# A change to a kernel

A Trainium2 kernel in raw Bass. Each change is traced through the code before it is run; then its result is given, and at the end why.

## The inputs

From the reference program:

~~~python
kernel_name = 'mk_seq_postln_d2_jaxref_r8_95e276'
~~~

The reference program's inputs, by name, type and shape:

~~~text
L0_attn_x: float32 [4, 512, 128]
L0_attn_ln_g: float32 [128]
L0_attn_ln_b: float32 [128]
L0_attn_W_h: float32 [128, 512]
L0_attn_b_h: float32 [512]
L0_attn_W_qk: float32 [128, 128]
L0_attn_b_qk: float32 [128]
L0_attn_os_gamma: float32 [4, 128]
L0_attn_os_beta: float32 [4, 128]
L0_attn_rel_emb: float32 [32, 1]
L0_attn_W_out: float32 [256, 128]
L0_attn_b_out: float32 [128]
L0_ffn_Wg: float32 [128, 8]
L0_ffn_We: float32 [8, 128, 128]
L1_attn_w_qkv: float32 [384, 128]
L1_attn_wq_map: float32 [8, 8]
L1_attn_bq_map: float32 [8]
L1_attn_wk_map: float32 [8, 8]
L1_attn_bk_map: float32 [8]
L1_attn_w_out: float32 [128, 128]
L1_ffn_bn_gamma: float32 [128]
L1_ffn_bn_beta: float32 [128]
L1_ffn_w_q: float32 [2048, 128]
L1_ffn_keys_p: float32 [8, 32, 2, 128]
L1_ffn_down: float32 [8192, 128]
L1_ffn_up: float32 [8192, 128]
~~~

## The kernel

This version passes the check below. Parts that the changes do not touch are left out, as marked.

~~~python
from contextlib import ExitStack
import numpy as np
import concourse.bass as bass
from concourse import mybir
ALU = mybir.AluOpType
ACT = mybir.ActivationFunctionType
X = mybir.AxisListType.X
F32 = mybir.dt.float32
F16 = mybir.dt.float16
U32 = mybir.dt.uint32
P = 128
EPS = 1e-5
MASKED = -1e30
WEIGHT_SCALE = 4096.0
class Sem:
    def __init__(self, handle, per=1, start=0):
        self.h, self.per, self.start, self.seen = handle, per, start, 0
    def at(self, b, k):
        return b * self.per + (k + self.start)
def wait(eng, s, b, k=None):
    eng.wait_ge(s.h, s.at(b, s.per if k is None else k))
def wait_last(eng, s, b):
    assert s.start
    eng.wait_ge(s.h, s.at(b, 0))
class Shared:
    pass
def bucket_of(rel, buckets=32, max_dist=128):
    nb = buckets // 2
    n, exact = abs(rel), nb // 2
    if n < exact:
        return n + (nb if rel < 0 else 0)
    large = np.log(np.float32(n) / np.float32(exact)) / np.float32(np.log(max_dist / exact)) * np.float32(nb - exact)
    return min(exact + int(large), nb - 1) + (nb if rel < 0 else 0)
def bucket_runs(group):
    row = [bucket_of(m - (group - 1)) for m in range(2 * group - 1)]
    runs, i = [], 0
    while i < len(row):
        j = i + 1
        step = row[j] - row[i] if j < len(row) and row[j] - row[i] in (0, 1) else 0
        while j < len(row) and row[j] - row[j - 1] == step:
            j += 1
        runs.append((i, j - i, row[i], step))
        i = j
    return runs
def build(nc, x, ln_g, ln_b, W_h, b_h, W_qk, b_qk, os_gamma, os_beta, rel_emb, W_out, b_out, Wg, We,
          w_qkv, wq_map, bq_map, wk_map, bk_map, w_out, bn_gamma, bn_beta, w_q, keys_p, down, up, out):
    B, N, D = x.shape
    HID = W_h.shape[1] // 2
    EC = HID // P
    GROUP = 32
    T = N // P
    E = Wg.shape[1]
    HEADS, HD = D // wq_map.shape[0], wq_map.shape[0]
    QUADS = HEADS // 4
    NH, NK, _, KD = keys_p.shape
    K = 8
    SETS = 2 * NH
    EH = NK * NK // P
    PAIRS = T // 2
    ctx = ExitStack()
    with ctx:
        def sb(name, shape, dt=F32):
            return ctx.enter_context(nc.sbuf_tensor(name, shape, dt))
        def sem(name, per=1):
            s = Sem(ctx.enter_context(nc.semaphore(name)), per)
            return s
        bank = [ctx.enter_context(nc.psum_tensor(f"bank{i}", [P, 512], F32)) for i in range(8)]
        ident = sb("ident", [P, P])
# ... lines 69 to 73 left out
        same_quad = sb("same_quad", [P, 4])
# ... lines 75 to 87 left out
        map_bias = sb("map_bias", [P, 2, HD])
        wcomb = sb("wcomb", [P, 3 * P])
        wout1, wout1_t = sb("wout1", [P, P]), sb("wout1_t", [P, P])
# ... lines 91 to 98 left out
        rel_row = nc.dram_tensor("rel_row", [2 * GROUP], F32, kind="Internal").ap()
# ... lines 100 to 105 left out
        def load(eng, group, dst, src):
            load_count[group] = load_count.get(group, 0) + 1
            eng.dma_start(dst, src, allow_slow_non_contiguous=True).then_inc(loaded[group].h, 16)
        def arrived(eng, group):
            eng.wait_ge(loaded[group].h, 16 * load_count[group])
        def col(v):
            return v.rearrange("(p a) -> p a", a=1)
        def rows(v, n=P):
            return bass.AP(v.tensor, v.offset, [[0, n]] + [list(s) for s in v.ap])
        def bc(ap, shape):
            return ap.broadcast_to(shape)
        setup_sb = ExitStack()
        wqn = setup_sb.enter_context(nc.sbuf_tensor("wqn", [P, SETS, P], F32))
        keysn = setup_sb.enter_context(nc.sbuf_tensor("keysn", [P, 2, 2, KD], F32))
        keys_t = setup_sb.enter_context(nc.sbuf_tensor("keys_t", [P, 2, 2, P], F32))
        downn = setup_sb.enter_context(nc.sbuf_tensor("downn", [P, EH, P], F32))
        iota_u = setup_sb.enter_context(nc.sbuf_tensor("iota_u", [P, P], F32))
        with nc.Block() as block:
# ... lines 124 to 195 left out
            def _(dve):
# ... lines 197 to 205 left out
                for i in range(2):
# ... lines 207 to 258 left out
        shared = Shared()
        shared.B, shared.D, shared.E, shared.EC, shared.EH, shared.GROUP = B, D, E, EC, EH, GROUP
        shared.HD, shared.HEADS, shared.HID, shared.K, shared.N, shared.NH = HD, HEADS, HID, K, N, NH
        shared.NK, shared.PAIRS, shared.QUADS, shared.SETS, shared.T, shared.arrived = NK, PAIRS, QUADS, SETS, T, arrived
        shared.b_col, shared.bank, shared.bc, shared.bet, shared.bh_gate, shared.bh_v = b_col, bank, bc, bet, bh_gate, bh_v
        shared.bias_t, shared.bn_b, shared.bn_g, shared.bn_mv, shared.bn_raw, shared.bn_scale = bias_t, bn_b, bn_g, bn_mv, bn_raw, bn_scale
        shared.bout, shared.bqk_col, shared.causal, shared.down_t, shared.dset, shared.g_col = bout, bqk_col, causal, down_t, dset, g_col
        shared.gam, shared.ident, shared.iota_e, shared.iota_hi, shared.iota_k, shared.iota_lo = gam, ident, iota_e, iota_hi, iota_k, iota_lo
        shared.keysim, shared.map_bias, shared.minus_half, shared.out, shared.same_quad, shared.upw = keysim, map_bias, minus_half, out, same_quad, upw
        shared.wcomb, shared.we, shared.wg, shared.wh, shared.wout0, shared.wout1_t = wcomb, we, wg, wh, wout0, wout1_t
        shared.wqk, shared.x3, shared.x3t, shared.x_in, shared.xall = wqk, x3, x3t, x_in, xall
        layers_loop(nc, shared)
        peer_loop(nc, shared)
def wait_apart(eng, spare, s, value):
    eng.wait_ge(s.h, value)
    eng.sem_inc(spare, 1)
# ... lines 275 to 280 left out
        ins = nc.vector.bn_aggr(mv[:, u, :], stats[:, u, :])
# ... lines 282 to 290 left out
def layers_loop(nc, v):
    B, N, D, T, E, EC, HID = v.B, v.N, v.D, v.T, v.E, v.EC, v.HID
    HEADS, HD, QUADS, GROUP = v.HEADS, v.HD, v.QUADS, v.GROUP
    bank, ident, bc, arrived = v.bank, v.ident, v.bc, v.arrived
    VW = HD + 1
    ctx = ExitStack()
    with ctx:
        def sb(name, shape, dt=F32):
            return ctx.enter_context(nc.sbuf_tensor(name, shape, dt))
        primed = []
        def sem(name, per=1, start=0):
            s = Sem(ctx.enter_context(nc.semaphore(name)), per, start)
            if start:
                primed.append(s)
            return s
        xres = sb("xres", [P, T, P])
        xh = sb("xh", [P, T, P])
# ... lines 308 to 318 left out
        x1 = sb("x1", [P, T, P])
# ... lines 320 to 324 left out
        wexp = sb("wexp", [P, T, E])
        z2 = sb("z2", [P, T, P])
        x2 = sb("x2", [P, T, P])
        x2t = sb("x2t", [P, N])
        pm = sb("pm", [P, 2 * HEADS, HD])
        pmax, pmin = sb("pmax", [P, 2 * HEADS]), sb("pmin", [P, 2 * HEADS])
        pe_in = sb("pe_in", [P, 2 * HEADS, 2, HD])
        psum_, prec = sb("psum_", [P, 2 * HEADS, 2]), sb("prec", [P, 2 * HEADS, 2])
        feat = sb("feat", [P, 2, HEADS, 32])
        vaug = sb("vaug", [P, HEADS, VW])
        qf_t, kf_t = sb("qf_t", [P, QUADS, P]), sb("kf_t", [P, QUADS, P])
        amask = sb("amask", [P, HEADS, P])
        state = sb("state", [P, 2, QUADS, 4, VW])
        state_new = sb("state_new", [P, QUADS, 4, VW])
        den = sb("den", [P, HEADS])
        y, yt = sb("y", [P, P]), sb("yt", [P, P])
        z3, x3b = sb("z3", [P, T, P]), sb("x3b", [P, T, P])
# ... lines 342 to 353 left out
        y_mm, y_used, x2_ok = sem("y_mm", T), sem("y_used", T), sem("x2_ok", T)
        x2t_mm, x2t_ok = sem("x2t_mm", 1), sem("x2t_ok", 1)
        qkv_mm, pm_ok, v_ok, spread_ok, fexp_ok, feat_ok = (sem("qkv_mm", T), sem("pm_ok", T), sem("v_ok", T),
                                                            sem("spread_ok", T), sem("fexp_ok", T), sem("feat_ok", T))
        ft_mm, qft_ok, kft_ok = sem("ft_mm", T), sem("qft_ok", T), sem("kft_ok", T)
        a_mm, amask_ok, num_mm, st_mm = sem("a_mm", T), sem("amask_ok", T), sem("num_mm", T), sem("st_mm", T - 1)
        st_ok, yv_ok, yt_mm, yt_ok = sem("st_ok", T - 1), sem("yv_ok", T), sem("yt_mm", T), sem("yt_ok", T)
        z3_mm, z3_ok, x3_ok, x3t_mm, x3t_ok = (sem("z3_mm", T), sem("z3_ok", T, 1), sem("x3_ok", T), sem("x3t_mm", 1),
                                               sem("x3t_ok", 1))
        bn_ok, x3_kept = sem("bn_ok", 1, 1), sem("x3_kept", 1, 1)
        var_ok, rstd_ok = sem("var_ok", 4), sem("rstd_ok", 4)
        spare = sem("spare").h
        own = sem("dve_own", 0)
        own.per = OWN_LAYERS
        pool_own = sem("pool_own", 2)
        with nc.Block() as block:
            @block.gpsimd
            def _(pool):
# ... lines 372 to 376 left out
                def inverse_root(b, k):
                    wait(pool, var_ok, b, k)
                    nc.gpsimd.tensor_tensor(rstd[:], rstd[:], bc(v.minus_half[:].unsqueeze(1), [P, T, 1]), ALU.pow)\
                        .then_inc(rstd_ok.h, 1)
                with pool.Fori(0, B) as b:
# ... lines 382 to 391 left out
                    for h in (1, 3):
                        nc.gpsimd.tensor_scalar(heads_t[:, h, :], qk_t[:], v.gam[:, h:h + 1], v.bet[:, h:h + 1],
                                                ALU.mult, ALU.add).then_inc(lin_ok.h, 1)
                    for k in (2, 3, 4):
                        inverse_root(b, k)
                    wait_apart(pool, spare, x3_ok, x3_ok.at(b, T))
                    nc.gpsimd.tensor_copy(v.x3[:, bass.ds(b * T, T), :], x3b[:]).then_inc(x3_kept.h, 1)
            @block.scalar
            def _(act):
                act.wait_ge(pads.h, 1)
                arrived(act, "l0")
                with act.Fori(0, B) as b:
# ... lines 404 to 429 left out
                    for u in range(T):
                        wait(act, pm_ok, b, u + 1)
                        if u:
                            wait(act, num_mm, b, u)
                        nc.scalar.copy(vaug[:, :, 0:HD],
                                       bank[0][:, 2 * P:3 * P].rearrange("p (h d) -> p h d", d=HD))\
                            .then_inc(v_ok.h, 1)
                        wait(act, spread_ok, b, u + 1)
                        nc.scalar.activation(pe_in[:], pe_in[:], ACT.Exp).then_inc(fexp_ok.h, 1)
                        wait(act, ft_mm, b, u + 1)
                        if u:
                            wait(act, num_mm, b, u)
                        nc.scalar.copy(qf_t[:].rearrange("p c t -> p (c t)"), bank[2][:]).then_inc(qft_ok.h, 1)
                        nc.scalar.copy(kf_t[:].rearrange("p c t -> p (c t)"), bank[3][:]).then_inc(kft_ok.h, 1)
                        wait(act, yt_mm, b, u + 1)
                        if u:
                            wait(act, z3_mm, b, u)
                        nc.scalar.copy(yt[:], bank[1][:, 288:288 + P]).then_inc(yt_ok.h, 1)
# ... lines 448 to 450 left out
            def _(dve):
                def step(ins, plain=False):
                    ins.then_inc(own.h, 1)
                    own.seen += 1
                    if plain:
                        wait_apart(dve, spare, own, own.at(bb, own.seen))
                    else:
                        dve.wait_ge(own.h, own.at(bb, own.seen))
                def norm(src, dst, done):
                    layer_norm(nc, dve, spare, bb, own, stats, mv, rstd, src, dst, T, var_ok, rstd_ok, done)
# ... lines 461 to 463 left out
                with dve.Fori(0, B) as b:
# ... lines 465 to 523 left out
                    for u in range(T):
                        wait(dve, y_mm, b, u + 1)
                        for e in range(E):
                            src = bank[(2, 6)[u % 2] + e // 4][:, P * (e % 4):P * (e % 4) + P]
                            ins = nc.vector.scalar_tensor_tensor(z2[:, u, :], src, wexp[:, u, e:e + 1],
                                                                 (z2 if e else x1)[:, u, :], ALU.mult, ALU.add)
                            if e < E - 1:
                                step(ins)
                        ins.then_inc(y_used.h, 1)
                    wait(dve, y_used, b)
                    norm(lambda u: z2[:, u, :], lambda u: x2[:, u, :], x2_ok)
                    for u in range(T):
                        wait(dve, qkv_mm, b, u + 1)
                        nc.vector.tensor_tensor(
                            pm[:].rearrange("p (i h) d -> p i h d", i=2),
                            bank[0][:, 0:2 * P].rearrange("p (i h d) -> p i h d", i=2, d=HD),
                            bc(v.map_bias[:].unsqueeze(2), [P, 2, HEADS, HD]), ALU.add).then_inc(pm_ok.h, 1)
                        wait(dve, pm_ok, b, u + 1)
                        nc.vector.tensor_reduce(pmax[:], pm[:], X, ALU.max)
                        step(nc.vector.tensor_reduce(pmin[:], pm[:], X, ALU.min))
                        nc.vector.tensor_tensor(pe_in[:, :, 0, :], pm[:], bc(pmax[:].unsqueeze(2), [P, 2 * HEADS, HD]),
                                                ALU.subtract)
                        nc.vector.tensor_tensor(pe_in[:, :, 1, :], bc(pmin[:].unsqueeze(2), [P, 2 * HEADS, HD]), pm[:],
                                                ALU.subtract).then_inc(spread_ok.h, 1)
                        wait(dve, fexp_ok, b, u + 1)
                        step(nc.vector.tensor_reduce(psum_[:], pe_in[:], X, ALU.add))
                        step(nc.vector.reciprocal(prec[:], psum_[:]))
                        if u:
                            if u < T:
                                wait(dve, st_mm, b, u)
                            wait(dve, ft_mm, b, u)
                        nc.vector.tensor_tensor(feat[:].rearrange("p i h (s f) -> p (i h) s f", s=4)[:, :, 0:2, :],
                                                pe_in[:], bc(prec[:].unsqueeze(3), [P, 2 * HEADS, 2, HD]), ALU.mult)\
                            .then_inc(feat_ok.h, 1)
                        if u < T - 1:
                            wait(dve, st_mm, b, u + 1)
                            fresh = bank[1][:, 144:288].rearrange("p (c g f) -> p c g f", c=QUADS, g=4)
                            keep = bc(v.same_quad[:].unsqueeze(1).unsqueeze(3), [P, QUADS, 4, VW])
                            if u == 0:
                                nc.vector.tensor_tensor(state[:, 1], fresh, keep, ALU.mult).then_inc(st_ok.h, 1)
                            else:
                                step(nc.vector.tensor_tensor(state_new[:], fresh, keep, ALU.mult))
                                nc.vector.tensor_tensor(state[:, (u + 1) % 2], state[:, u % 2], state_new[:], ALU.add)\
                                    .then_inc(st_ok.h, 1)
                        wait(dve, a_mm, b, u + 1)
                        for g in range(4):
                            ins = nc.vector.tensor_tensor(
                                amask[:].rearrange("p (c g) t -> p g c t", g=4)[:, g],
                                bank[4 + g][:].rearrange("p (c t) -> p c t", c=QUADS),
                                bc(v.causal[:].unsqueeze(1), [P, QUADS, P]), ALU.mult)
                        ins.then_inc(amask_ok.h, 1)
                        wait(dve, num_mm, b, u + 1)
                        nd = bank[1][:, 0:HEADS * VW].rearrange("p (h f) -> p h f", f=VW)
                        step(nc.vector.tensor_scalar(den[:], nd[:, :, HD], 1e-6, None, ALU.max))
                        step(nc.vector.reciprocal(den[:], den[:]))
                        nc.vector.tensor_tensor(y[:].rearrange("p (h d) -> p h d", d=HD), nd[:, :, 0:HD],
                                                bc(den[:].unsqueeze(2), [P, HEADS, HD]), ALU.mult)\
                            .then_inc(yv_ok.h, 1)
                        wait(dve, z3_mm, b, u + 1)
                        nc.vector.tensor_tensor(z3[:, u, :], x2[:, u, :], bank[0][:, 3 * P:4 * P], ALU.add)\
                            .then_inc(z3_ok.h, 1)
# ... lines 585 to 592 left out
            def _(pe):
# ... lines 594 to 596 left out
                with pe.Fori(0, B) as b:
# ... lines 598 to 667 left out
                    for u in range(T):
                        if u:
                            wait(pe, z3_ok, b, u)
                        nc.tensor.matmul(bank[0][:, 0:3 * P], x2t[:, P * u:P * u + P], v.wcomb[:],
                                         start=True, stop=True).then_inc(qkv_mm.h, 1)
                        wait(pe, feat_ok, b, u + 1)
                        if u:
                            wait(pe, kft_ok, b, u)
                        for i in range(2):
                            for c in range(QUADS):
                                ins = nc.tensor.transpose(
                                    bank[2 + i][:, P * c:P * c + P],
                                    feat[:, i, 4 * c:4 * c + 4, :].rearrange("p h f -> p (h f)"), ident[:])
                        ins.then_inc(ft_mm.h, 1)
                        wait(pe, v_ok, b, u + 1)
                        if u < T - 1:
                            for c in range(QUADS):
                                ins = nc.tensor.matmul(bank[1][:, 144 + 36 * c:144 + 36 * c + 36],
                                                       feat[:, 1, 4 * c:4 * c + 4, :].rearrange("p h f -> p (h f)"),
                                                       vaug[:, 4 * c:4 * c + 4, :].rearrange("p h f -> p (h f)"),
                                                       start=True, stop=True)
                            ins.then_inc(st_mm.h, 1)
                        wait(pe, qft_ok, b, u + 1)
                        wait(pe, kft_ok, b, u + 1)
                        if u:
                            wait(pe, amask_ok, b, u)
                        for c in range(QUADS):
                            for g in range(4):
                                r = slice(32 * g, 32 * g + 32)
                                ins = nc.tensor.matmul(bank[4 + g][:, P * c:P * c + P], kf_t[r, c, :], qf_t[r, c, :],
                                                       start=True, stop=True)
                        ins.then_inc(a_mm.h, 1)
                        wait(pe, amask_ok, b, u + 1)
                        if u < T - 1:
                            wait(pe, st_ok, b, u + 1)
                        first = True
                        if u:
                            for c in range(QUADS):
                                nc.tensor.matmul(bank[1][:, 36 * c:36 * c + 36], qf_t[:, c, :],
                                                 state[:, u % 2, c].rearrange("p g f -> p (g f)"),
                                                 start=first, stop=False, skip_group_check=True)
                                first = False
                        for h in range(HEADS):
                            ins = nc.tensor.matmul(bank[1][:, VW * h:VW * h + VW], amask[:, h, :], vaug[:, h, :],
# ... lines 712 to 714 left out
                        wait(pe, yv_ok, b, u + 1)
                        nc.tensor.transpose(bank[1][:, 288:288 + P], y[:], ident[:]).then_inc(yt_mm.h, 1)
                        wait(pe, yt_ok, b, u + 1)
                        nc.tensor.matmul(bank[0][:, 3 * P:4 * P], yt[:], v.wout1_t[:], start=True, stop=True)\
                            .then_inc(z3_mm.h, 1)
# ... lines 720 to 724 left out
OWN_LAYERS = 84
OWN_PEER = 37
def peer_loop(nc, v):
    B, N, T, NH, NK, K, SETS, EH, PAIRS = v.B, v.N, v.T, v.NH, v.NK, v.K, v.SETS, v.EH, v.PAIRS
    bank, ident, bc, arrived = v.bank, v.ident, v.bc, v.arrived
    HK = NH * K
    LB = 512 // (2 * EH)
    QB = P // LB
    ctx = ExitStack()
    with ctx:
        def sb(name, shape, dt=F32):
            return ctx.enter_context(nc.sbuf_tensor(name, shape, dt))
        primed = []
        def sem(name, per=1, start=0):
            s = Sem(ctx.enter_context(nc.semaphore(name)), per, start)
            if start:
                primed.append(s)
            return s
# ... lines 743 to 774 left out
        spare = sem("spare4").h
        own = sem("dve_own4", OWN_PEER)
        with nc.Block() as block:
            @block.sync
            def _(sp):
                with sp.Fori(0, B) as b:
                    wait(sp, o4_ok, b)
                    sp.dma_start(v.out[bass.ds(b, 1), :, :].rearrange("a (t p) d -> p (a t) d", p=P), o4[:])\
                        .then_inc(stored.h, 16)
                sp.wait_ge(stored.h, stored.start + 16 * B)
# ... lines 785 to 832 left out
                def step(ins, plain=False):
                    ins.then_inc(own.h, 1)
                    own.seen += 1
                    if plain:
                        wait_apart(dve, spare, own, own.at(bb, own.seen))
                    else:
                        dve.wait_ge(own.h, own.at(bb, own.seen))
# ... lines 840 to 850 left out
                    def first_choice(u):
                        wait_apart(dve, spare, ksim_ok, ksim_ok.at(b, u + 1))
                        for s in range(SETS):
                            ins = nc.vector.max(side[:, u, s, :], keysims[:, u, s, :])
                        step(ins, True)
                        for s in range(SETS):
                            ins = nc.vector.max_index(side_i[:, u, s, :], side[:, u, s, :], keysims[:, u, s, :])
                        ins.then_inc(side_ok.h, 1)
# ... lines 859 to 915 left out
                    def residual(p):
                        wait(dve, out_mm, b, 2 * p + 2)
                        for u in (2 * p, 2 * p + 1):
                            nc.vector.tensor_tensor(z4[:, u, :], bank[p][:, P * (u % 2):P * (u % 2) + P],
                                                    v.x3[:, bass.ds(b * T + u, 1), :].rearrange("p a d -> p (a d)"),
                                                    ALU.add).then_inc(z4_ok.h, 1)
# ... lines 922 to 988 left out
_INS = ["L0_attn_x", "L0_attn_ln_g", "L0_attn_ln_b", "L0_attn_W_h", "L0_attn_b_h", "L0_attn_W_qk", "L0_attn_b_qk",
# ... lines 990 to 993 left out
def kernel(**inputs):
# ... lines 995 to 999 left out
    for name in _INS:
        a = _np.ascontiguousarray(inputs[name])
        arrays[f"in_{name}"] = a
        args.append(nc.dram_tensor(f"in_{name}", a.shape, mybir.dt.from_np(a.dtype), kind="ExternalInput").ap())
    shape = inputs["L0_attn_x"].shape
    args.append(nc.dram_tensor("out_0", shape, F32, kind="ExternalOutput").ap())
# ... lines 1006 to 1009 left out
~~~

## The check

Each version is built for the chip and then run in the instruction-level simulator with its race detector on. The run must end, and the outputs must be finite and agree with the reference within bounds. A version can fail by a data race, a semaphore race, a deadlock, NaN or inf, wrong values, a read of memory that it has not written, or a refusal by the build. The simulator fills memory that was never written with NaN and refuses most reads of bytes that still belong to an earlier tile.

## Change 1, to the kernel above

~~~diff
--- before.py
+++ after.py
@@ -64,7 +64,8 @@
         def sem(name, per=1):
             s = Sem(ctx.enter_context(nc.semaphore(name)), per)
             return s
-        bank = [ctx.enter_context(nc.psum_tensor(f"bank{i}", [P, 512], F32)) for i in range(8)]
+        psum = ctx.enter_context(nc.psum_tensor("psum", [P, 8, 512], F32))
+        bank = [psum[:, i, :] for i in range(8)]
         ident = sb("ident", [P, P])
         flip = sb("flip", [GROUP, P])
         spread = sb("spread", [HD, P])
@@ -86,6 +87,7 @@
         wqkv = sb("wqkv", [P, 3, P])
         maps_t, maps_bd = sb("maps_t", [HD, 2, HD]), sb("maps_bd", [P, 2, HEADS, HD])
         map_bias = sb("map_bias", [P, 2, HD])
+        map_bias_all = sb("map_bias_all", [P, 2, HEADS, HD])
         wcomb = sb("wcomb", [P, 3 * P])
         wout1, wout1_t = sb("wout1", [P, P]), sb("wout1_t", [P, P])
         bn_g, bn_b = sb("bn_g", [P, 1]), sb("bn_b", [P, 1])
@@ -203,6 +205,8 @@
                 nc.vector.tensor_copy(iota_lo[:], bc(iota_u[:, :].unsqueeze(2), [P, P, P])).then_inc(dset.h, 1)
                 dve.wait_ge(consts.h, 3)
                 dve.wait_ge(setup_mm.h, 1)
+                arrived(dve, "l1")
+                nc.vector.tensor_copy(map_bias_all[:], bc(map_bias[:].unsqueeze(2), [P, 2, HEADS, HD]))
                 for i in range(2):
                     nc.vector.tensor_tensor(maps_bd[:, i], same8[:],
                                             bc(bank[0][:, HD * i:HD * i + HD].unsqueeze(1), [P, HEADS, HD]),
@@ -267,6 +271,7 @@
         shared.keysim, shared.map_bias, shared.minus_half, shared.out, shared.same_quad, shared.upw = keysim, map_bias, minus_half, out, same_quad, upw
         shared.wcomb, shared.we, shared.wg, shared.wh, shared.wout0, shared.wout1_t = wcomb, we, wg, wh, wout0, wout1_t
         shared.wqk, shared.x3, shared.x3t, shared.x_in, shared.xall = wqk, x3, x3t, x_in, xall
+        shared.psum, shared.map_bias_all = psum, map_bias_all
         layers_loop(nc, shared)
         peer_loop(nc, shared)
 def wait_apart(eng, spare, s, value):
@@ -291,7 +296,7 @@
 def layers_loop(nc, v):
     B, N, D, T, E, EC, HID = v.B, v.N, v.D, v.T, v.E, v.EC, v.HID
     HEADS, HD, QUADS, GROUP = v.HEADS, v.HD, v.QUADS, v.GROUP
-    bank, ident, bc, arrived = v.bank, v.ident, v.bc, v.arrived
+    bank, psum, ident, bc, arrived = v.bank, v.psum, v.ident, v.bc, v.arrived
     VW = HD + 1
     ctx = ExitStack()
     with ctx:
@@ -326,19 +331,18 @@
         z2 = sb("z2", [P, T, P])
         x2 = sb("x2", [P, T, P])
         x2t = sb("x2t", [P, N])
-        pm = sb("pm", [P, 2 * HEADS, HD])
-        pmax, pmin = sb("pmax", [P, 2 * HEADS]), sb("pmin", [P, 2 * HEADS])
-        pe_in = sb("pe_in", [P, 2 * HEADS, 2, HD])
-        psum_, prec = sb("psum_", [P, 2 * HEADS, 2]), sb("prec", [P, 2 * HEADS, 2])
-        feat = sb("feat", [P, 2, HEADS, 32])
-        vaug = sb("vaug", [P, HEADS, VW])
-        qf_t, kf_t = sb("qf_t", [P, QUADS, P]), sb("kf_t", [P, QUADS, P])
-        amask = sb("amask", [P, HEADS, P])
-        state = sb("state", [P, 2, QUADS, 4, VW])
-        state_new = sb("state_new", [P, QUADS, 4, VW])
-        den = sb("den", [P, HEADS])
-        y, yt = sb("y", [P, P]), sb("yt", [P, P])
-        z3, x3b = sb("z3", [P, T, P]), sb("x3b", [P, T, P])
+        pm = sb("pm", [P, T, 2 * HEADS, HD])
+        pmax, pmin = sb("pmax", [P, T * 2 * HEADS]), sb("pmin", [P, T * 2 * HEADS])
+        pe_in = sb("pe_in", [P, T * 2 * HEADS, 2, HD])
+        psum_, prec = sb("psum_", [P, T * 2 * HEADS, 2]), sb("prec", [P, T * 2 * HEADS, 2])
+        feat = sb("feat", [P, T, 2, HEADS, 32])
+        vaug = sb("vaug", [P, T, HEADS, VW])
+        qf_t, kf_t = sb("qf_t", [P, T, QUADS, P]), sb("kf_t", [P, T, QUADS, P])
+        amask = sb("amask", [P, 2, HEADS, P])
+        state = sb("state", [P, T - 1, QUADS, 4, VW])
+        den = sb("den", [P, T, HEADS])
+        y, yt = xh, sb("yt", [P, N])
+        z3, x3b = z, sb("x3b", [P, T, P])
         stats, mv, rstd = sb("stats", [P, T, 6]), sb("mv", [P, T, 2]), sb("rstd", [P, T, 1])
         pads = sem("pads")
         xh_ok, xht_mm, normed_ok = sem("xh_ok", T), sem("xht_mm", 1), sem("normed_ok", 1)
@@ -353,13 +357,14 @@
         shift_ok, exp_ok = sem("shift_ok", 1), sem("exp_ok", 1)
         y_mm, y_used, x2_ok = sem("y_mm", T), sem("y_used", T), sem("x2_ok", T)
         x2t_mm, x2t_ok = sem("x2t_mm", 1), sem("x2t_ok", 1)
-        qkv_mm, pm_ok, v_ok, spread_ok, fexp_ok, feat_ok = (sem("qkv_mm", T), sem("pm_ok", T), sem("v_ok", T),
-                                                            sem("spread_ok", T), sem("fexp_ok", T), sem("feat_ok", T))
-        ft_mm, qft_ok, kft_ok = sem("ft_mm", T), sem("qft_ok", T), sem("kft_ok", T)
-        a_mm, amask_ok, num_mm, st_mm = sem("a_mm", T), sem("amask_ok", T), sem("num_mm", T), sem("st_mm", T - 1)
-        st_ok, yv_ok, yt_mm, yt_ok = sem("st_ok", T - 1), sem("yv_ok", T), sem("yt_mm", T), sem("yt_ok", T)
-        z3_mm, z3_ok, x3_ok, x3t_mm, x3t_ok = (sem("z3_mm", T), sem("z3_ok", T, 1), sem("x3_ok", T), sem("x3t_mm", 1),
-                                               sem("x3t_ok", 1))
+        qkv_mm, pm_ok, v_ok, min_ok, neg_ok = (sem("qkv_mm", T), sem("pm_ok", 2), sem("v_ok", 2), sem("min_ok", 2),
+                                               sem("neg_ok", 2))
+        pos_ok, fexp_ok, feat_ok = sem("pos_ok", 2), sem("fexp_ok", 2), sem("feat_ok", 2)
+        ft_mm, ft_ok = sem("ft_mm", T), sem("ft_ok", T)
+        a_mm, amask_dve, acopy_ok, amask_pool = sem("a_mm", T), sem("amask_dve", T), sem("acopy_ok", T), sem("amask_pool", T)
+        st_mm, st_ok, num_mm, y_ok = sem("st_mm", 1), sem("st_ok", 1), sem("num_mm", T), sem("y_ok", 1)
+        yt_mm, yt_ok, z3_mm, z3_ok = sem("yt_mm", 1), sem("yt_ok", 1), sem("z3_mm", 1), sem("z3_ok", 1, 1)
+        x3_ok, x3t_mm, x3t_ok = sem("x3_ok", T), sem("x3t_mm", 1), sem("x3t_ok", 1)
         bn_ok, x3_kept = sem("bn_ok", 1, 1), sem("x3_kept", 1, 1)
         var_ok, rstd_ok = sem("var_ok", 4), sem("rstd_ok", 4)
         spare = sem("spare").h
@@ -392,8 +397,20 @@
                     for h in (1, 3):
                         nc.gpsimd.tensor_scalar(heads_t[:, h, :], qk_t[:], v.gam[:, h:h + 1], v.bet[:, h:h + 1],
                                                 ALU.mult, ALU.add).then_inc(lin_ok.h, 1)
-                    for k in (2, 3, 4):
+                    for k in (2, 3):
                         inverse_root(b, k)
+                    for i in range(2):
+                        rows = slice(2 * HEADS * 2 * i, 2 * HEADS * 2 * (i + 1))
+                        wait(pool, min_ok, b, i + 1)
+                        nc.gpsimd.tensor_tensor(pe_in[:, rows, 1, :], bc(pmin[:, rows].unsqueeze(2), [P, 4 * HEADS, HD]),
+                                                pm[:, 2 * i:2 * i + 2].rearrange("p t h d -> p (t h) d"),
+                                                ALU.subtract).then_inc(neg_ok.h, 1)
+                    for u in range(T):
+                        wait_apart(pool, spare, acopy_ok, acopy_ok.at(b, u + 1))
+                        half = amask[:, u % 2].rearrange("p (c g) t -> p c g t", g=4)[:, :, 2:4, :]
+                        nc.gpsimd.affine_select(half, half, pattern=[[0, QUADS], [0, 2], [1, P]], compare_op=ALU.is_ge,
+                                                fill=0.0, base=0, channel_multiplier=-1).then_inc(amask_pool.h, 1)
+                    inverse_root(b, 4)
                     wait_apart(pool, spare, x3_ok, x3_ok.at(b, T))
                     nc.gpsimd.tensor_copy(v.x3[:, bass.ds(b * T, T), :], x3b[:]).then_inc(x3_kept.h, 1)
             @block.scalar
@@ -427,24 +444,30 @@
                     nc.scalar.activation(gate[:], gate[:], ACT.Exp).then_inc(exp_ok.h, 1)
                     wait(act, x2t_mm, b)
                     nc.scalar.copy(x2t[:], bank[4][:]).then_inc(x2t_ok.h, 1)
-                    for u in range(T):
-                        wait(act, pm_ok, b, u + 1)
-                        if u:
-                            wait(act, num_mm, b, u)
-                        nc.scalar.copy(vaug[:, :, 0:HD],
-                                       bank[0][:, 2 * P:3 * P].rearrange("p (h d) -> p h d", d=HD))\
+                    for i in range(2):
+                        wait(act, pm_ok, b, i + 1)
+                        nc.scalar.copy(vaug[:, 2 * i:2 * i + 2, :, 0:HD],
+                                       psum[:, 2 * i:2 * i + 2, 2 * P:3 * P].rearrange("p t (h d) -> p t h d", d=HD))\
                             .then_inc(v_ok.h, 1)
-                        wait(act, spread_ok, b, u + 1)
-                        nc.scalar.activation(pe_in[:], pe_in[:], ACT.Exp).then_inc(fexp_ok.h, 1)
+                    for i in range(2):
+                        rows = slice(4 * HEADS * i, 4 * HEADS * (i + 1))
+                        wait(act, pos_ok, b, i + 1)
+                        wait(act, neg_ok, b, i + 1)
+                        nc.scalar.activation(pe_in[:, rows], pe_in[:, rows], ACT.Exp).then_inc(fexp_ok.h, 1)
+                    for u in range(T):
                         wait(act, ft_mm, b, u + 1)
-                        if u:
-                            wait(act, num_mm, b, u)
-                        nc.scalar.copy(qf_t[:].rearrange("p c t -> p (c t)"), bank[2][:]).then_inc(qft_ok.h, 1)
-                        nc.scalar.copy(kf_t[:].rearrange("p c t -> p (c t)"), bank[3][:]).then_inc(kft_ok.h, 1)
-                        wait(act, yt_mm, b, u + 1)
-                        if u:
-                            wait(act, z3_mm, b, u)
-                        nc.scalar.copy(yt[:], bank[1][:, 288:288 + P]).then_inc(yt_ok.h, 1)
+                        q = 4 + 2 * (u % 2)
+                        nc.scalar.copy(qf_t[:, u].rearrange("p c t -> p (c t)"), bank[q])
+                        nc.scalar.copy(kf_t[:, u].rearrange("p c t -> p (c t)"), bank[q + 1]).then_inc(ft_ok.h, 1)
+                    for u in range(T):
+                        wait(act, a_mm, b, u + 1)
+                        if u >= 2:
+                            wait(act, num_mm, b, u - 1)
+                        nc.scalar.copy(amask[:, u % 2].rearrange("p (c g) t -> p g c t", g=4)[:, 2:4],
+                                       psum[:, 6:8, :].rearrange("p g (c t) -> p g c t", c=QUADS))\
+                            .then_inc(acopy_ok.h, 1)
+                    wait(act, yt_mm, b)
+                    nc.scalar.copy(yt[:], bank[2]).then_inc(yt_ok.h, 1)
                     wait(act, x3t_mm, b)
                     nc.scalar.copy(v.x3t[:, bass.ds(b * N, N)], bank[4][:]).then_inc(x3t_ok.h, 1)
             @block.vector
@@ -521,67 +544,79 @@
                     step(ins)
                     step(nc.vector.tensor_tensor(hit0[:], hit0[:], hit1[:], ALU.add))
                     step(nc.vector.tensor_tensor(wexp[:], hit0[:], bc(lsum[:].unsqueeze(2), [P, T, E]), ALU.mult), True)
-                    for u in range(T):
-                        wait(dve, y_mm, b, u + 1)
+                    for p in range(T // 2):
                         for e in range(E):
-                            src = bank[(2, 6)[u % 2] + e // 4][:, P * (e % 4):P * (e % 4) + P]
-                            ins = nc.vector.scalar_tensor_tensor(z2[:, u, :], src, wexp[:, u, e:e + 1],
-                                                                 (z2 if e else x1)[:, u, :], ALU.mult, ALU.add)
-                            if e < E - 1:
-                                step(ins)
-                        ins.then_inc(y_used.h, 1)
+                            for t in range(2):
+                                u = 2 * p + t
+                                if e == 0:
+                                    wait(dve, y_mm, b, u + 1)
+                                else:
+                                    dve.wait_ge(own.h, own.at(b, own.seen - 1))
+                                src = bank[(2, 6)[t] + e // 4][:, P * (e % 4):P * (e % 4) + P]
+                                ins = nc.vector.scalar_tensor_tensor(z2[:, u, :], src, wexp[:, u, e:e + 1],
+                                                                     (z2 if e else x1)[:, u, :], ALU.mult, ALU.add)
+                                if e < E - 1:
+                                    ins.then_inc(own.h, 1)
+                                    own.seen += 1
+                                else:
+                                    ins.then_inc(y_used.h, 1)
                     wait(dve, y_used, b)
                     norm(lambda u: z2[:, u, :], lambda u: x2[:, u, :], x2_ok)
-                    for u in range(T):
-                        wait(dve, qkv_mm, b, u + 1)
+                    for i in range(2):
+                        wait(dve, qkv_mm, b, 2 * i + 2)
                         nc.vector.tensor_tensor(
-                            pm[:].rearrange("p (i h) d -> p i h d", i=2),
-                            bank[0][:, 0:2 * P].rearrange("p (i h d) -> p i h d", i=2, d=HD),
-                            bc(v.map_bias[:].unsqueeze(2), [P, 2, HEADS, HD]), ALU.add).then_inc(pm_ok.h, 1)
-                        wait(dve, pm_ok, b, u + 1)
-                        nc.vector.tensor_reduce(pmax[:], pm[:], X, ALU.max)
-                        step(nc.vector.tensor_reduce(pmin[:], pm[:], X, ALU.min))
-                        nc.vector.tensor_tensor(pe_in[:, :, 0, :], pm[:], bc(pmax[:].unsqueeze(2), [P, 2 * HEADS, HD]),
-                                                ALU.subtract)
-                        nc.vector.tensor_tensor(pe_in[:, :, 1, :], bc(pmin[:].unsqueeze(2), [P, 2 * HEADS, HD]), pm[:],
-                                                ALU.subtract).then_inc(spread_ok.h, 1)
-                        wait(dve, fexp_ok, b, u + 1)
-                        step(nc.vector.tensor_reduce(psum_[:], pe_in[:], X, ALU.add))
-                        step(nc.vector.reciprocal(prec[:], psum_[:]))
-                        if u:
-                            if u < T:
-                                wait(dve, st_mm, b, u)
-                            wait(dve, ft_mm, b, u)
-                        nc.vector.tensor_tensor(feat[:].rearrange("p i h (s f) -> p (i h) s f", s=4)[:, :, 0:2, :],
-                                                pe_in[:], bc(prec[:].unsqueeze(3), [P, 2 * HEADS, 2, HD]), ALU.mult)\
+                            pm[:, 2 * i:2 * i + 2].rearrange("p t h d -> p t (h d)"), psum[:, 2 * i:2 * i + 2, 0:2 * P],
+                            bc(v.map_bias_all[:].rearrange("p i h d -> p (i h d)").unsqueeze(1), [P, 2, 2 * P]),
+                            ALU.add).then_inc(pm_ok.h, 1)
+                    for i in range(2):
+                        rows = slice(4 * HEADS * i, 4 * HEADS * (i + 1))
+                        half = pm[:, 2 * i:2 * i + 2].rearrange("p t h d -> p (t h) d")
+                        wait(dve, pm_ok, b, i + 1)
+                        nc.vector.tensor_reduce(pmin[:, rows], half, X, ALU.min).then_inc(min_ok.h, 1)
+                        step(nc.vector.tensor_reduce(pmax[:, rows], half, X, ALU.max))
+                        nc.vector.tensor_tensor(pe_in[:, rows, 0, :], half,
+                                                bc(pmax[:, rows].unsqueeze(2), [P, 4 * HEADS, HD]),
+                                                ALU.subtract).then_inc(pos_ok.h, 1)
+                    for i in range(2):
+                        rows = slice(4 * HEADS * i, 4 * HEADS * (i + 1))
+                        wait(dve, fexp_ok, b, i + 1)
+                        step(nc.vector.tensor_reduce(psum_[:, rows], pe_in[:, rows], X, ALU.add))
+                        step(nc.vector.reciprocal(prec[:, rows], psum_[:, rows]))
+                        nc.vector.tensor_tensor(
+                            feat[:].rearrange("p t i h (s f) -> p (t i h) s f", s=4)[:, rows, 0:2, :],
+                            pe_in[:, rows], bc(prec[:, rows].unsqueeze(3), [P, 4 * HEADS, 2, HD]), ALU.mult)\
                             .then_inc(feat_ok.h, 1)
-                        if u < T - 1:
-                            wait(dve, st_mm, b, u + 1)
-                            fresh = bank[1][:, 144:288].rearrange("p (c g f) -> p c g f", c=QUADS, g=4)
-                            keep = bc(v.same_quad[:].unsqueeze(1).unsqueeze(3), [P, QUADS, 4, VW])
-                            if u == 0:
-                                nc.vector.tensor_tensor(state[:, 1], fresh, keep, ALU.mult).then_inc(st_ok.h, 1)
-                            else:
-                                step(nc.vector.tensor_tensor(state_new[:], fresh, keep, ALU.mult))
-                                nc.vector.tensor_tensor(state[:, (u + 1) % 2], state[:, u % 2], state_new[:], ALU.add)\
-                                    .then_inc(st_ok.h, 1)
+                    wait(dve, st_mm, b)
+                    step(nc.vector.tensor_tensor(
+                        state[:].rearrange("p t c g f -> p (t c) g f"),
+                        bank[2][:, 0:(T - 1) * HEADS * VW].rearrange("p (a g f) -> p a g f", g=4, f=VW),
+                        bc(v.same_quad[:].unsqueeze(1).unsqueeze(3), [P, (T - 1) * QUADS, 4, VW]), ALU.mult))
+                    for u in range(1, T - 1):
+                        ins = nc.vector.tensor_tensor(state[:, u], state[:, u], state[:, u - 1], ALU.add)
+                        if u < T - 2:
+                            step(ins)
+                    ins.then_inc(st_ok.h, 1)
+                    for u in range(T):
                         wait(dve, a_mm, b, u + 1)
-                        for g in range(4):
+                        if u >= 2:
+                            wait(dve, num_mm, b, u - 1)
+                        for g in range(2):
                             ins = nc.vector.tensor_tensor(
-                                amask[:].rearrange("p (c g) t -> p g c t", g=4)[:, g],
-                                bank[4 + g][:].rearrange("p (c t) -> p c t", c=QUADS),
+                                amask[:, u % 2].rearrange("p (c g) t -> p g c t", g=4)[:, g],
+                                bank[4 + g].rearrange("p (c t) -> p c t", c=QUADS),
                                 bc(v.causal[:].unsqueeze(1), [P, QUADS, P]), ALU.mult)
-                        ins.then_inc(amask_ok.h, 1)
-                        wait(dve, num_mm, b, u + 1)
-                        nd = bank[1][:, 0:HEADS * VW].rearrange("p (h f) -> p h f", f=VW)
-                        step(nc.vector.tensor_scalar(den[:], nd[:, :, HD], 1e-6, None, ALU.max))
-                        step(nc.vector.reciprocal(den[:], den[:]))
-                        nc.vector.tensor_tensor(y[:].rearrange("p (h d) -> p h d", d=HD), nd[:, :, 0:HD],
-                                                bc(den[:].unsqueeze(2), [P, HEADS, HD]), ALU.mult)\
-                            .then_inc(yv_ok.h, 1)
-                        wait(dve, z3_mm, b, u + 1)
-                        nc.vector.tensor_tensor(z3[:, u, :], x2[:, u, :], bank[0][:, 3 * P:4 * P], ALU.add)\
-                            .then_inc(z3_ok.h, 1)
+                        ins.then_inc(amask_dve.h, 1)
+                    wait(dve, num_mm, b)
+                    nd = psum[:, 0:2, :].rearrange("p a (t f) -> p (a t) f", t=2)[:, :, 0:HEADS * VW]\
+                        .rearrange("p t (h f) -> p t h f", f=VW)
+                    step(nc.vector.tensor_scalar(den[:], nd[:, :, :, HD], 1e-6, None, ALU.max))
+                    step(nc.vector.reciprocal(den[:], den[:]))
+                    nc.vector.tensor_tensor(y[:].rearrange("p t (h d) -> p t h d", d=HD), nd[:, :, :, 0:HD],
+                                            bc(den[:].unsqueeze(3), [P, T, HEADS, HD]), ALU.mult)\
+                        .then_inc(y_ok.h, 1)
+                    wait(dve, z3_mm, b)
+                    nc.vector.tensor_tensor(z3[:], x2[:], bank[3].rearrange("p (t d) -> p t d", t=T), ALU.add)\
+                        .then_inc(z3_ok.h, 1)
                     wait(dve, z3_ok, b)
                     wait_last(dve, x3_kept, b)
                     norm(lambda u: z3[:, u, :], lambda u: x3b[:, u, :], x3_ok)
@@ -666,63 +701,78 @@
                     ins.then_inc(x2t_mm.h, 1)
                     wait(pe, x2t_ok, b)
                     for u in range(T):
-                        if u:
-                            wait(pe, z3_ok, b, u)
-                        nc.tensor.matmul(bank[0][:, 0:3 * P], x2t[:, P * u:P * u + P], v.wcomb[:],
+                        nc.tensor.matmul(bank[u][:, 0:3 * P], x2t[:, P * u:P * u + P], v.wcomb[:],
                                          start=True, stop=True).then_inc(qkv_mm.h, 1)
-                        wait(pe, feat_ok, b, u + 1)
-                        if u:
-                            wait(pe, kft_ok, b, u)
+                    for u in range(T):
+                        if u % 2 == 0:
+                            wait(pe, feat_ok, b, u // 2 + 1)
+                        if u >= 2:
+                            wait(pe, ft_ok, b, u - 1)
                         for i in range(2):
                             for c in range(QUADS):
                                 ins = nc.tensor.transpose(
-                                    bank[2 + i][:, P * c:P * c + P],
-                                    feat[:, i, 4 * c:4 * c + 4, :].rearrange("p h f -> p (h f)"), ident[:])
+                                    bank[4 + 2 * (u % 2) + i][:, P * c:P * c + P],
+                                    feat[:, u, i, 4 * c:4 * c + 4, :].rearrange("p h f -> p (h f)"), ident[:])
                         ins.then_inc(ft_mm.h, 1)
-                        wait(pe, v_ok, b, u + 1)
-                        if u < T - 1:
-                            for c in range(QUADS):
-                                ins = nc.tensor.matmul(bank[1][:, 144 + 36 * c:144 + 36 * c + 36],
-                                                       feat[:, 1, 4 * c:4 * c + 4, :].rearrange("p h f -> p (h f)"),
-                                                       vaug[:, 4 * c:4 * c + 4, :].rearrange("p h f -> p (h f)"),
-                                                       start=True, stop=True)
-                            ins.then_inc(st_mm.h, 1)
-                        wait(pe, qft_ok, b, u + 1)
-                        wait(pe, kft_ok, b, u + 1)
+                    wait(pe, v_ok, b)
+                    for u in range(T - 1):
+                        for c in range(QUADS):
+                            at = HEADS * VW * u + 4 * VW * c
+                            ins = nc.tensor.matmul(bank[2][:, at:at + 4 * VW],
+                                                   feat[:, u, 1, 4 * c:4 * c + 4, :].rearrange("p h f -> p (h f)"),
+                                                   vaug[:, u, 4 * c:4 * c + 4, :].rearrange("p h f -> p (h f)"),
+                                                   start=True, stop=True)
+                    ins.then_inc(st_mm.h, 1)
+                    def scores(u):
                         if u:
-                            wait(pe, amask_ok, b, u)
+                            wait(pe, amask_dve, b, u)
+                            wait(pe, acopy_ok, b, u)
+                        else:
+                            wait(pe, ft_ok, b)
                         for c in range(QUADS):
                             for g in range(4):
                                 r = slice(32 * g, 32 * g + 32)
-                                ins = nc.tensor.matmul(bank[4 + g][:, P * c:P * c + P], kf_t[r, c, :], qf_t[r, c, :],
-                                                       start=True, stop=True)
+                                ins = nc.tensor.matmul(bank[4 + g][:, P * c:P * c + P], kf_t[r, u, c, :],
+                                                       qf_t[r, u, c, :], start=True, stop=True)
                         ins.then_inc(a_mm.h, 1)
-                        wait(pe, amask_ok, b, u + 1)
-                        if u < T - 1:
-                            wait(pe, st_ok, b, u + 1)
-                        first = True
+                    def numerators(u):
+                        wait(pe, amask_dve, b, u + 1)
+                        wait(pe, amask_pool, b, u + 1)
+                        at, first = 256 * (u % 2), True
                         if u:
+                            if u == 1:
+                                wait(pe, st_ok, b)
                             for c in range(QUADS):
-                                nc.tensor.matmul(bank[1][:, 36 * c:36 * c + 36], qf_t[:, c, :],
-                                                 state[:, u % 2, c].rearrange("p g f -> p (g f)"),
+                                nc.tensor.matmul(bank[u // 2][:, at + 36 * c:at + 36 * c + 36], qf_t[:, u, c, :],
+                                                 state[:, u - 1, c].rearrange("p g f -> p (g f)"),
                                                  start=first, stop=False, skip_group_check=True)
                                 first = False
                         for h in range(HEADS):
-                            ins = nc.tensor.matmul(bank[1][:, VW * h:VW * h + VW], amask[:, h, :], vaug[:, h, :],
+                            ins = nc.tensor.matmul(bank[u // 2][:, at + VW * h:at + VW * h + VW],
+                                                   amask[:, u % 2, h, :], vaug[:, u, h, :],
                                                    start=first, stop=True, skip_group_check=True)
                             first = False
                         ins.then_inc(num_mm.h, 1)
-                        wait(pe, yv_ok, b, u + 1)
-                        nc.tensor.transpose(bank[1][:, 288:288 + P], y[:], ident[:]).then_inc(yt_mm.h, 1)
-                        wait(pe, yt_ok, b, u + 1)
-                        nc.tensor.matmul(bank[0][:, 3 * P:4 * P], yt[:], v.wout1_t[:], start=True, stop=True)\
-                            .then_inc(z3_mm.h, 1)
+                    scores(0)
+                    for u in range(T):
+                        if u < T - 1:
+                            scores(u + 1)
+                        numerators(u)
+                    wait(pe, y_ok, b)
+                    for u in range(T):
+                        ins = nc.tensor.transpose(bank[2][:, P * u:P * u + P], y[:, u, :], ident[:])
+                    ins.then_inc(yt_mm.h, 1)
+                    wait(pe, yt_ok, b)
+                    for u in range(T):
+                        ins = nc.tensor.matmul(bank[3][:, P * u:P * u + P], yt[:, P * u:P * u + P], v.wout1_t[:],
+                                               start=True, stop=True)
+                    ins.then_inc(z3_mm.h, 1)
                     for u in range(T):
                         wait(pe, x3_ok, b, u + 1)
                         ins = nc.tensor.transpose(
                             bank[4][:, P * u:P * u + P], x3b[:, u, :], ident[:])
                     ins.then_inc(x3t_mm.h, 1)
-OWN_LAYERS = 84
+OWN_LAYERS = 72
 OWN_PEER = 37
 def peer_loop(nc, v):
     B, N, T, NH, NK, K, SETS, EH, PAIRS = v.B, v.N, v.T, v.NH, v.NK, v.K, v.SETS, v.EH, v.PAIRS
~~~

### Trace

1. Hunks in order.
   - PSUM becomes one tensor `psum` [P, 8, 512], and `bank[i]` is a slice of it.
   - Setup adds `map_bias_all`, filled on Vector after `arrived(dve, "l1")`.
   - SBUF: `pm`, `pe_in`, `feat`, `vaug`, `qf_t`, `kf_t`, `den`, `yt` gain a T dimension. `amask` gets 2 slots and `state` T-1. `y` aliases `xh`, `z3` aliases `z`.
   - Semaphores: the per-u set becomes, among others, pm_ok, v_ok, min_ok, neg_ok, pos_ok, fexp_ok, feat_ok (per 2), ft_mm, ft_ok, a_mm, amask_dve, acopy_ok, amask_pool, num_mm (per T), and st_mm, st_ok, y_ok, yt_mm, yt_ok, z3_mm, z3_ok (per 1).
   - GpSimd: two subtractions and four `affine_select`.
   - ScalarE: v copies, Exp by halves, q/k copies, amask copies for banks 6 and 7, one yt copy.
   - Vector: the z2 accumulation interleaves two token tiles with lagged `own` waits; the attention part is batched.
   - PE: qkv into banks 0-3, transposes into banks 4-7, states in bank 2, scores in 4-7, numerators in 0-1, yt in 2, z3 in 3.
   - `OWN_LAYERS` 84 to 72.

2. Sizes. `144 = HEADS * VW` and 36 = 4 * VW give VW 9, HD 8, HEADS 16, QUADS 4. Bank 4 holding N columns gives T = 4. `bank[(2, 6)[t] + e // 4]` fits E up to 8.

3. Does 72 match the number of `own` increments? Removed per iteration: 3 steps per u for pmin, psum_ and prec, 2 per u for den, and 2 for `state_new`: 12 + 8 + 2 = 22. Added: pmax 2, psum_/prec 4, state product 1, one state add (u = 1), den 2 = 10. The z2 section keeps T(E-1) increments. 84 - 12 = 72, so the stride agrees.

4. GpSimd and ScalarE halves of `pe_in`. The GpSimd slice `2 * HEADS * 2 * i` is 64i, and ScalarE's `4 * HEADS * i` is 64i too. GpSimd waits min_ok, whose increment follows a read of `pm` after pm_ok; ScalarE waits pos_ok and neg_ok. The operands of the GpSimd op are all SBUF. Closed by `wait(act, neg_ok, b, i + 1)`.

5. PSUM banks 0-3 for qkv. PE writes them after x2t_ok; the y accumulators in banks 2 and 3 were read before y_used, which precedes x2. The first Vector add waits qkv_mm 2 and reads banks 0-1; PE may be writing 2-3, other banks. ScalarE reads banks 0-1 only after pm_ok 1, while Vector moves to banks 2-3. No shared bank at one time.

6. States in bank 2: PE waits `wait(pe, v_ok, b)`, both halves, so readers of bank 2 are done. Columns reach 3*144 = 432, under 512. Vector's product waits st_mm; the adds run for u = 1, 2 with a step between, so state 2 reads a finished state 1. `st_ok` comes from the last.

7. Transposes u = 0 use banks 4, 5; u = 1 use 6, 7; u = 2 waits ft_ok 1 and u = 3 waits ft_ok 2. Score tile 0 waits ft_ok 4. Each ft_ok increment sits on the second copy of the pair, and ScalarE's queue is strict FIFO, so the first copy has been served ahead of it.

8. Can scores and numerators deadlock? Order: scores 0, scores 1, numerators 0, scores 2, numerators 1, scores 3, numerators 2, numerators 3. Scores 1 needs amask_dve 1 and acopy_ok 1, both from a_mm 1. Vector's u = 2 needs a_mm 3 and num_mm 1; both precede anything PE waits on from it. For u = 3, num_mm 2 follows numerators 1, issued before scores 3. No cycle. Slot u % 2 is overwritten only after numerators u-2 have finished.

9. Is GpSimd's mask the causal one? It keeps t - p >= 0, key on the partition, query on the free axis, the same side that a causal state recurrence needs. The slice selects g = 2, 3, those that ScalarE copied. Vector's g = 0, 1 are disjoint bytes.

10. Numerators: `at` is 0 or 256, bank u // 2. For u = 1 the first matmul's start flag clears the bits of bank 0, not its data, as the Trainium skill's PSUM page states. Tile 0's sums are complete by then, so they stay. The other heads of tile 0 find cleared bits and overwrite. The view `(t f)` with t = 2 has stride 256, matching.

11. Aliases: `y` = `xh` is written after num_mm; `xh` is otherwise an early normalised buffer, and PE's later reads end before z3_mm, which Vector waits. `z` uses are partly in left-out lines; no printed line conflicts. Setup lines behind "l1" and the `vaug` ones column are also left out, and no fault is drawn from them.

12. Now the interleaved z2 loop. Take p = 0, E = 8, and let s be `own.seen` on entry.
   - e = 0: t = 0 increments to s+1, t = 1 to s+2.
   - e = 1, t = 0: wait value `own.seen - 1` = s+1, the writer of z2[:, 0]. Correct. It increments to s+3.
   - e = 1, t = 1: seen is s+3, wait s+2, the writer of z2[:, 1]. Correct.
   - Middle, e = 4, t = 0: seen s+8, wait s+7, which is e = 3, t = 0. Correct.
   - e = 6: t = 0 gives s+13, t = 1 gives s+14.
   - e = 7, t = 0: seen s+14, wait s+13. Correct. It takes the `else` branch, `ins.then_inc(y_used.h, 1)`, and `own.seen` stays s+14.
   - e = 7, t = 1: `dve.wait_ge(own.h, own.at(b, own.seen - 1))` is again s+13. The operand z2[:, 1, :] was written by e = 6, t = 1, whose completion is s+14.

13. Does something else order that pair? Between the two lies only e = 7, t = 0, with the same wait s+13. No y_mm wait stands at e = 7, and one for PE would not cover Vector's write. The later `wait(dve, y_used, b)` comes after the read. The old loop used `step(ins)`, waiting for the exact last increment; that wait went with the rewrite. The Trainium skill's Vector engine page says the DRAIN is not a data-visibility fence and that a same-engine read after write needs a semaphore. It also reports that one intervening op hid staleness in measurements; that is an observation about the chip, not an ordering edge. A race detector sees a write and a read of z2[:, 1, :], plus a second write to it, with no edge. The pair p = 1 repeats it on z2[:, 3, :].

14. Ranking. The setup, counts, banks and masks hold on printed lines. The one defect is the last expert of each odd token tile, present in every iteration and on every schedule as a missing edge, ahead of the attention code. Values would probably come out right, so the forecast is a data race report on `z2`. The remaining doubt is whether an intervening instruction counts as ordering for the detector.

Verdict before the run: it fails with a data race (chance of passing: 14 in 100).

### Result

The version failed with a data race.

~~~text
RaceCondition: Single-core race (core 0)
READ(z2) without proper synchronization with prior op WRITE(z2) which is DVE instruction #90, but this READ is only synchronized with DVE instructions through #89.
Prior Instruction I-667 : DVE TensorScalarPtr wait:S[dve_own]>=R[DVE_tmp_664] out=[dt.float32@z2_set+128:[[512, 128], [1, 128]]] in=[dt.float32@psum_set+3840:[[4096, 128], [1, 128]], dt.float32@wexp_set+14:[[32, 128], [1, 1]], dt.float32@z2_set+128:[[512, 128], [1, 128]]] op0=AluOpType.mult reverse0=False op1=AluOpType.add reverse1=False apply_transpose=False is_tensor_scalar_addr=False is_scalar_tensor_tensor=True is_tensor_tensor_scan=False negate_second_output=False  update:S[dve_own]++1
Current Instruction I-673 : DVE TensorScalarPtr wait:S[dve_own]>=R[DVE_tmp_668] out=[dt.float32@z2_set+128:[[512, 128], [1, 128]]] in=[dt.float32@psum_set+3968:[[4096, 128], [1, 128]], dt.float32@wexp_set+15:[[32, 128], [1, 1]], dt.float32@z2_set+128:[[512, 128], [1, 128]]] op0=AluOpType.mult reverse0=False op1=AluOpType.add reverse1=False apply_transpose=False is_tensor_scalar_addr=False is_scalar_tensor_tensor=True is_tensor_tensor_scan=False negate_second_output=False  update:S[y_used]++1
~~~

## Trying a fix

Steps 12 and 13 found this fault. Instruction #90, I-667, writes z2 offset 128 for e = 6, t = 1; I-673, with `wexp_set+15` and the `y_used` increment, is e = 7, t = 1, synchronized only through #89. That last wait needs `own.seen` without the lag; p = 1 shares the line.

~~~diff
--- before.py
+++ after.py
@@ -552,5 +552,6 @@
                                     wait(dve, y_mm, b, u + 1)
                                 else:
-                                    dve.wait_ge(own.h, own.at(b, own.seen - 1))
+                                    lag = 0 if t == 1 and e == E - 1 else 1
+                                    dve.wait_ge(own.h, own.at(b, own.seen - lag))
                                 src = bank[(2, 6)[t] + e // 4][:, P * (e % 4):P * (e % 4) + P]
                                 ins = nc.vector.scalar_tensor_tensor(z2[:, u, :], src, wexp[:, u, e:e + 1],
~~~

At e = 7, t = 1 the wait becomes s+14, which counts the write of `z2[:, 1, :]`; the same holds for `z2[:, 3, :]` in the second pair. All other waits keep a lag of one. No increment is added, so `OWN_LAYERS` stays 72, and the awaited instruction is already issued, so no deadlock arises. The remaining risk is a later fault in the rewritten attention part, such as the aliases with `xh` and `z`, whose other uses are partly left out. Chance of passing: 82 in 100.

The patched version passed the check.

The pass confirms that the exact count orders the last expert's read, and that the rest of the change holds in the simulator; the patched version was not run on a chip. The patch cures the fault and adds no more order than that read needs. It gives up no part of the change: every other wait in that branch keeps its lag of one, so the two tiles stay interleaved. No other printed wait uses the lag.

## Why change 1 failed

The rule comes from the Trainium skill's Vector engine page: a same-engine read after write needs a semaphore. Before the change, `step(ins)` supplied it, since each tile's chain waited for the newest count before its next expert.

Chip harm is unclear (not run). One Vector instruction stands between the pair, and that page measured that one intervening op removed staleness. That is a measurement on other shapes, with no guarantee.

The trace in hindsight. Steps 12 and 13 decided it, and they hold. The recount of `OWN_LAYERS` in step 3 holds too. The doubt left in step 14, whether an intervening instruction counts as order for the detector, is settled: it does not. Step 11 left the aliases of `xh` and `z`, the `vaug` ones column and the "l1" loads to left-out lines; the patched version, with only this wait changed, passed, so the simulator finds no fault there. Step 14's guess that values come out right stays untested.

To carry over. When interleaved accumulation chains on one engine wait at a fixed lag on a shared counter, recount each wait that follows an instruction which increments a different semaphore, because the fixed lag can then name the wrong producer.
